# A change to a kernel

A Trainium2 kernel in raw Bass. Each change is traced through the code before it is run; then its result is given, and at the end why.

## The inputs

From the reference program:

~~~python
kernel_name = 'mk_vit_tower_d2_tok_img1024_r4_39a4b9'
~~~

The reference program's inputs, by name, type and shape:

~~~text
x: float32 [32, 3, 96, 96]
L0_tok_W: float32 [256, 768]
L0_tok_b: float32 [256]
L0_attn_wq: float32 [256, 256]
L0_attn_wk: float32 [256, 256]
L0_attn_wv: float32 [256, 256]
L0_attn_wo: float32 [256, 256]
L0_ffn_w1: float32 [1024, 256]
L0_ffn_conv_w: float32 [1024, 1, 3]
L0_ffn_conv_b: float32 [1024]
L0_ffn_w2: float32 [256, 1024]
L1_attn_a_params: float32 [128]
L1_attn_B_w: float32 [256, 256]
L1_attn_C_w: float32 [256, 256]
L1_attn_D: float32 [256]
L1_ffn_W_exp: float32 [256, 1024]
L1_ffn_b_exp: float32 [1024]
L1_ffn_up_weights: float32 [10, 512, 2, 2]
L1_ffn_up_bias: float32 [1024]
L1_ffn_down_weights: float32 [10, 512, 2, 2]
L1_ffn_W_con: float32 [1024, 256]
L1_ffn_b_con: float32 [256]
L1_ffn_down_bias: float32 [256]
~~~

## The kernel

This version passes the check below. Parts that the changes do not touch are left out, as marked.

~~~python
from contextlib import ExitStack
import numpy as np
import concourse.bass as bass
from concourse import mybir
F32 = mybir.dt.float32
BF16 = mybir.dt.bfloat16
I32 = mybir.dt.int32
ALU = mybir.AluOpType
ACT = mybir.ActivationFunctionType
AX_X = mybir.AxisListType.X
P = 128
IMGS, SIDE, PATCH, CH = 32, 96, 16, 3
T = (SIDE // PATCH) ** 2
NTOK = IMGS * T
NT = NTOK // P
D = 256
DC = D // P
IN = PATCH * PATCH * CH
INC = IN // P
H, DK = 16, 16
HID = 1024
HC = HID // P
G = 4
GT = NTOK // G
GI = IMGS // G
QUADS = IMGS // 4
Q0 = T - 32
NEG = -1.0e30
ROUND = 1.5 * 2.0**23
EPS = 1e-5
LOGB = 7
TILES_OF_GROUP = [-(-GT * (g + 1) // P) for g in range(G)]
LN_GROUPS = [(0 if g == 0 else TILES_OF_GROUP[g - 1], TILES_OF_GROUP[g]) for g in range(G)]
HALF_TILES = [TILES_OF_GROUP[1], NT]
TRIPLES = [(c, 3 * k, min(3, 8 - 3 * k)) for c in range(2) for k in range(3)]
BIG = [t for t in TRIPLES if t[2] == 3]
SMALL = [t for t in TRIPLES if t[2] == 2]
def pair_blocks(stage):
    s = 1 << (stage - LOGB)
    return [(p // s * 2 * s + p % s, p // s * 2 * s + p % s + s) for p in range(4)]
def vit_tower(nc, d, out):
    with ExitStack() as ctx:
        def sb(name, shape, dt=F32):
            return ctx.enter_context(nc.sbuf_tensor(name, shape, dt))
        def sem(name):
            return ctx.enter_context(nc.semaphore(name))
        wide = ctx.enter_context(nc.psum_tensor("wide", [P, 4, 512], F32))
        rows = [ctx.enter_context(nc.psum_tensor(f"rows{i}", [P, 512], F32)) for i in range(2)]
        turn = [ctx.enter_context(nc.psum_tensor(f"turn{i}", [P, 512], F32)) for i in range(2)]
# ... lines 50 to 58 left out
        def view(region, start, *shape):
            n = int(np.prod(shape))
            v = region[:, start:start + n]
            if len(shape) == 1:
                return v
            names = "abcd"[:len(shape)]
            return v.rearrange(f"p ({' '.join(names)}) -> p {' '.join(names)}",
                               **{k: s for k, s in zip(names[1:], shape[1:])})
        x_in = view(region_x, 0, NT, INC, P)
        k2 = view(region_x, 0, DC, 2, NTOK)
# ... lines 69 to 75 left out
        qT = view(region_h, 0, DC, NTOK)
        vm = view(region_h, DC * NTOK, DC, IMGS, 3 * T)
# ... lines 78 to 80 left out
        qk_raw = [view(region_r, 0, DC, GT), view(region_r, 576, DC, GT)]
# ... lines 82 to 84 left out
        v_raw = view(region_r, 3456, DC, GT)
        sm = [view(region_r, 576 * i, H, T) for i in range(2)]
        pr = [view(region_r, 1152 + 576 * i, H, T) for i in range(2)]
        on = [view(region_r, 2304 + 256 * i, H, DK) for i in range(2)]
        ptb = [view(region_r, 2816 + 512 * i, 4, P) for i in range(2)]
        pts = [view(region_r, 3840 + 256 * i, 2, P) for i in range(2)]
        oT = xT
# ... lines 92 to 105 left out
        q4 = view(region_w, 0, DC, P)
        p4 = view(region_w, 256, H, 32)
        pt4 = view(region_w, 768, 4, P)
# ... lines 109 to 123 left out
        vbd = [sb(f"vbd{i}", [P, DC, 4, 8 * (DK + 1)]) for i in range(2)]
        vm4 = sb("vm4", [P, DC, 4, P])
        sm4 = sb("sm4", [P, H, 32])
# ... lines 127 to 139 left out
        rec = sb("rec", [P, H])
# ... lines 141 to 144 left out
        def part(n):
            at[0] += n
            return consts[:, at[0] - n:at[0]]
        ident = part(P)
        cos_t, sin_t = part(T), part(T)
        k_mask, v_mask, v4_mask = part(2), part(3), part(4)
        causal, causal4 = part(T), part(32)
        ind3, ind4 = part(8), part(8)
# ... lines 153 to 157 left out
        names = """ld_wtok ld_consts ld_vecs ld_bias ld_qkv ld_w1 ld_w2 ld_ssm ld_wo ld_rows ld_up
# ... lines 159 to 162 left out
            q4_ok sm4_ps vt4_ps vt4_sb pt4_ps pt4_sb o4_ps o4_on ot4_ps ot4_sb vbd_ones
# ... lines 164 to 169 left out
        S = {n: sem(n) for n in names}
        count = {n: 0 for n in names}
        def inc(ins, name):
            count[name] += 1
            ins.then_inc(S[name], 1)
            return count[name]
        block = ctx.enter_context(nc.Block())
        def dve_program(dve):
            tt, ts, stt = dve.tensor_tensor, dve.tensor_scalar, dve.scalar_tensor_tensor
            def step(ins):
                dve.wait_ge(S["dve"], inc(ins, "dve"))
            def stats(j):
                step(dve.bn_stats(stat[:, j % 2, :], h[:, j, :]))
                inc(dve.bn_aggr(mv[:, j, :], stat[:, j % 2, :]), "ln_mv")
            def normalise(s, g):
                lo, hi = LN_GROUPS[g]
                dve.wait_ge(S["ln_rstd"], s * G + g + 1)
                for j in range(lo, hi):
                    inc(ts(u[:, j, :], h[:, j, :], mv[:, j, 0:1], rstd[:, j:j + 1], ALU.subtract, ALU.mult), "ln_x")
            def normalise_behind(s, j):
                for g in range(G - 1):
                    if j == LN_GROUPS[g][1]:
                        normalise(s, g)
# ... lines 193 to 200 left out
            def magnitudes(w, n):
                inc(dve.tensor_reduce(tiny[:, n:n + 1], w, AX_X, ALU.add, apply_absolute_value=True), "w_sum")
# ... lines 203 to 240 left out
            def images(ap):
                return ap.rearrange("p c (i t) -> p (c i) t", t=T)
            for g in range(G):
                cols = slice(g * GT, (g + 1) * GT)
                for a in range(2):
                    i = 2 * g + a
                    dve.wait_ge(S["qk_raw"], i + 1)
                    if i >= 2:
                        dve.wait_ge(S["rope"], i - 1)
# ... lines 250 to 255 left out
                    else:
# ... lines 257 to 260 left out
                        for j in range(2):
                            inc(ts(k2[:, :, j, cols], k_rot, k_mask[:, j:j + 1], None, ALU.mult), "rope_k")
                dve.wait_ge(S["v_raw"], g + 1)
                v4 = v_raw.rearrange("p c (i t) -> p c i t", t=T)
                for r in range(4):
# ... lines 266 to 273 left out
            def softmax(dst, mask, keys):
                for c in range(DC):
                    src = wide[:, :, c * 2 * keys:(c + 1) * 2 * keys].rearrange("p r (j k) -> p r j k", j=2)
                    n = inc(tt(dst[:, 8 * c:8 * c + 8, :].rearrange("p (r j) k -> p r j k", j=2), src,
                               mask.unsqueeze(1).unsqueeze(1).broadcast_to([P, 4, 2, keys]), ALU.add), "sc_sm")
                dve.wait_ge(S["sc_sm"], n)
                step(dve.tensor_reduce(mx[:, :], dst, AX_X, ALU.max))
                inc(tt(dst, dst, mx[:, :].unsqueeze(2).broadcast_to([P, H, keys]), ALU.subtract), "sm_sub")
            def divide(dst, name):
                o = rows[1][:, 0:H * 17].rearrange("p (h e) -> p h e", e=17)
                step(dve.reciprocal(rec[:, :], o[:, :, 16]))
                inc(tt(dst, o[:, :, 0:DK], rec[:, :].unsqueeze(2).broadcast_to([P, H, DK]), ALU.mult), name)
            dve.wait_ge(S["sm4_ps"], 1)
            softmax(sm4[:, :, :], causal4, 32)
            dve.wait_ge(S["o4_ps"], 1)
            divide(on[1], "o4_on")
            for qd in range(QUADS + 1):
                if qd < QUADS:
                    dve.wait_ge(S["sc_ps"], qd + 1)
                    if qd >= 2:
                        dve.wait_ge(S["sm_exp"], qd)
                    softmax(sm[qd % 2], causal, T)
                if qd:
                    dve.wait_ge(S["o_ps"], qd)
                    if qd >= 3:
                        dve.wait_ge(S["ot_ps"], qd - 2)
                    if qd == 2:
                        dve.wait_ge(S["ot4_ps"], 1)
                    divide(on[(qd - 1) % 2], "o_on")
            def quantise(g):
                lo, hi = LN_GROUPS[g]
                normalise(1, g)
                dve.wait_ge(S["ln_x"], NT + hi)
                step(dve.tensor_reduce(q_sc[:, 0, lo:hi], u[:, lo:hi, :], AX_X, ALU.max, apply_absolute_value=True))
                step(ts(q_sc[:, 3, lo:hi], q_sc[:, 0, lo:hi], 1e-5, 1.0 / 127.0, ALU.max, ALU.mult))
                step(dve.reciprocal(q_sc[:, 2, lo:hi], q_sc[:, 3, lo:hi]))
                for j in range(lo, hi):
                    ins = ts(u[:, j, :], u[:, j, :], q_sc[:, 2, j:j + 1], ROUND, ALU.mult, ALU.add)
                step(ins)
                for j in range(lo, hi):
                    if j >= 2:
                        dve.wait_ge(S["xq_ps"], j - 1)
                    inc(ts(xq[j % 2][:, :], u[:, j, :], ROUND + 127.0, ROUND, ALU.min, ALU.subtract), "xq_ok")
# ... lines 317 to 321 left out
            def dequantise(n):
                half, m = divmod(n, HC)
                dve.wait_ge(S["f1_ps"], n + 1)
                if n >= 3:
                    dve.wait_ge(S["f1_y0"], n - 2)
                if m == 0:
                    dve.wait_ge(S["xq_t"], HALF_TILES[half])
                inc(tt(conv_a[n % 3].rearrange("p (q t) -> p q t", q=2), wide[:, 2 * (n % 2):2 * (n % 2) + 2, 0:GT],
                       inv_rows[:, 2 * GT * half:2 * GT * (half + 1)].rearrange("p (q t) -> p q t", q=2), ALU.mult), "f1_a")
            def convolve(n):
                m = n % HC
                a = conv_a[n % 3].rearrange("p (i t) -> p i t", t=T)
                y = conv_y[n % 2].rearrange("p (i t) -> p i t", t=T)
                dve.wait_ge(S["f1_y0"], n + 1)
                step(stt(y[:, :, 1:T], a[:, :, 0:T - 1], cw[:, m, 0:1], y[:, :, 1:T], ALU.mult, ALU.add))
                inc(stt(y[:, :, 0:T - 1], a[:, :, 1:T], cw[:, m, 2:3], y[:, :, 0:T - 1], ALU.mult, ALU.add), "f1_y")
# ... lines 338 to 349 left out
            def token_scale(j):
                dve.wait_ge(S["mx_ps"], j + 1)
                step(dve.tensor_reduce(q_sc[:, 0, j:j + 1], turn[j % 2][:, 0:P], AX_X, ALU.max))
                step(ts(q_sc[:, 5, j:j + 1], q_sc[:, 0, j:j + 1], 1e-5, 1.0 / 127.0, ALU.max, ALU.mult))
                inc(dve.reciprocal(q_sc[:, 4, j:j + 1], q_sc[:, 5, j:j + 1]), "mx_sc")
                inc(ts(q_sc[:, 1, j:j + 1], q_sc[:, 5, j:j + 1], tiny[:, 5:6], None, ALU.mult), "dve")
            def quantise_hidden(j):
                tile = slice(j * P, j * P + P)
                dve.wait_ge(S["ms_sb"], j + 1)
                step(tt(q_tmp[j % 2], h2[:, :, tile], inv_rows[:, tile].unsqueeze(1).broadcast_to([P, HC, P]), ALU.mult))
                inc(ts(hq[:, :, tile], q_tmp[j % 2], ROUND, ROUND, ALU.add, ALU.subtract), "q2_ok")
            def add_projection(j):
                dve.wait_ge(S["f2_ps"], j + 1)
                n = inc(stt(h[:, j, :], rows[j % 2][:, 0:D], q_sc[:, 1, j:j + 1], h[:, j, :], ALU.mult, ALU.add), "f2_h")
                dve.wait_ge(S["f2_h"], n)
                stats(j)
# ... lines 366 to 395 left out
            def across(stage, dst, src, weight):
                blocks = pair_blocks(stage)
                for q, (a, b) in enumerate(blocks):
                    for r, o in enumerate((a, b)):
                        ins = ts(dst[:, o, :], src[:, b, :], weight(q, r, 1), None, ALU.mult)
                step(ins)
                for q, (a, b) in enumerate(blocks):
                    for r, o in enumerate((a, b)):
                        ins = stt(dst[:, o, :], src[:, a, :], weight(q, r, 0), dst[:, o, :], ALU.mult, ALU.add)
                return ins
# ... lines 406 to 411 left out
            def powered(ap, table):
                return ap.unsqueeze(1).broadcast_to([P, table, T])
            def ph(ap):
                return ap.rearrange("p (i t) -> p i t", t=T)
# ... lines 416 to 460 left out
        def _(sp):
# ... lines 462 to 477 left out
            sp.dma_start(con_bias[:, 0, :], d["b_con"].broadcast_to([P, D])).then_inc(S["ld_rows"], 16)
            sp.dma_start(con_bias[:, 1, :], d["down_bias"].broadcast_to([P, D])).then_inc(S["ld_rows"], 16)
            sp.wait_ge(S["ssm_ps"], 8)
            sp.dma_start(up_e, d["w_exp"].rearrange("p (b n) -> p b n", b=HC)).then_inc(S["ld_up"], 16)
            at_f = 0
            for s in range(LOGB):
                n = 16 << s
                q, lo = P >> s, 1 << s
                src = d[f"up{s}"].unsqueeze(1).broadcast_to([q, lo, n])
                sp.dma_start(up_tab[:, at_f:at_f + n], src).then_inc(S["ld_up"], 16)
                at_f += n
            sp.wait_ge(S["f2_ps"], NT)
            sp.dma_start(con_a, d["w_con"].rearrange("p (b n) -> p b n", b=HC)).then_inc(S["ld_con"], 16)
            at_f = 0
            for s in range(LOGB - 1, -1, -1):
                n = 16 << (LOGB - 1 - s)
                hi, q = P >> (s + 1), 2 << s
                src = d[f"down{s}"].unsqueeze(0).broadcast_to([hi, q, n])
                sp.dma_start(down_tab[:, at_f:at_f + n], src).then_inc(S["ld_down"], 16)
                at_f += n
            for j in range(NT):
# ... lines 499 to 502 left out
        def _(pe):
            mm = pe.matmul
            def ln_transposes(s, wait_free):
                for j in range(NT):
                    n = max(s - 1, 0) * NT + j
                    pe.wait_ge(S["ln_x"], s * NT + j + 1)
                    if n >= 2:
                        pe.wait_ge(S["ln_t"], n - 1)
                    for c in range(DC):
                        ins = pe.transpose(turn[n % 2][:, c * P:c * P + P], u[:, j, c * P:c * P + P], ident)
                    inc(ins, "ln_ps")
                    yield j
# ... lines 515 to 542 left out
            for g in range(G):
# ... lines 544 to 547 left out
                for a in range(3):
                    if n >= 2:
                        m = n - 2
                        if m % 3 == 2:
                            pe.wait_ge(S["v_raw"], m // 3 + 1)
                        else:
                            pe.wait_ge(S["qk_raw"], m // 3 * 2 + m % 3 + 1)
                    b = 2 * (n % 2)
                    for c in range(DC):
# ... lines 557 to 561 left out
            pe.wait_ge(S["q4_ok"], 1)
            pe.wait_ge(S["qk_raw"], 2 * G)
            pe.wait_ge(S["v_raw"], G)
            for c in range(DC):
                for r in range(4):
                    strip = slice(32 * r, 32 * r + 32)
                    for o in range(4):
                        keys = k2[strip, c, :, :].rearrange("p j (i t) -> p j i t", t=T)[:, :, 8 * o:8 * o + 8, 0:Q0]
                        ins = mm(wide[32 * o:32 * o + 32, r, c * 64:c * 64 + 64], q4[strip, c, 32 * o:32 * o + 32], keys,
                                 start=c == 0, stop=True, skip_group_check=True)
            inc(ins, "sm4_ps")
            pe.wait_ge(S["v_mask"], G)
            for c in range(DC):
                if c:
                    pe.wait_ge(S["vt4_sb"], c)
                for o in range(4):
                    ins = pe.transpose(rows[0][:, o * P:o * P + P], vm4[:, c, o, :], ident)
                inc(ins, "vt4_ps")
            pe.wait_ge(S["sm_exp"], 1)
            for g4 in range(4):
                ins = pe.transpose(turn[0][:, g4 * P:g4 * P + P], p4[:, 4 * g4:4 * g4 + 4, :], ident)
            inc(ins, "pt4_ps")
            pe.wait_ge(S["pt4_sb"], 1)
            pe.wait_ge(S["vt4_sb"], 2)
            for c in range(DC):
                for g4 in range(2):
                    for o in range(4):
                        ins = mm(rows[1][32 * o:32 * o + 32, c * 136 + g4 * 68:c * 136 + g4 * 68 + 68],
                                 pt4[:, 2 * c + g4, 32 * o:32 * o + 32], vbd[1][:, c, o, g4 * 68:g4 * 68 + 68],
                                 start=c == 0 and g4 == 0, stop=True, skip_group_check=True)
            inc(ins, "o4_ps")
            pe.wait_ge(S["o4_on"], 1)
            for c in range(DC):
                ins = pe.transpose(turn[1][:, c * P:c * P + P], on[1][:, 8 * c:8 * c + 8, :], ident)
            inc(ins, "ot4_ps")
            def scores(qd):
                if qd == 0:
                    pe.wait_ge(S["sc_sm"], 2)
                    pe.wait_ge(S["rope_k"], 2 * G)
                else:
                    pe.wait_ge(S["sc_sm"], 2 * (qd + 1))
                for c in range(DC):
                    for r in range(4):
                        strip = slice(32 * r, 32 * r + 32)
                        for i in range(4):
                            t0 = (4 * qd + i) * T
                            ins = mm(wide[32 * i:32 * i + 32, r, c * 72:c * 72 + 72], qT[strip, c, t0 + Q0:t0 + T],
                                     k2[strip, c, :, t0:t0 + T], start=c == 0, stop=True, skip_group_check=True)
                inc(ins, "sc_ps")
            def out_turn(qd):
                pe.wait_ge(S["o_on"], qd + 1)
                pe.wait_ge(S["pt_sb"], min(qd + 2, QUADS))
                if qd:
                    pe.wait_ge(S["ot_sb"], qd)
                for c in range(DC):
                    ins = pe.transpose(turn[1][:, 256 + c * P:256 + c * P + P], on[qd % 2][:, 8 * c:8 * c + 8, :], ident)
                inc(ins, "ot_ps")
            scores(0)
            for qd in range(QUADS):
                if qd + 1 < QUADS:
                    scores(qd + 1)
                for c in range(DC):
                    n = 2 * qd + c
                    if n:
                        pe.wait_ge(S["vt_sb"], n)
                    else:
                        pe.wait_ge(S["v_mask"], G)
                    for i in range(4):
                        ins = pe.transpose(rows[0][0:3 * T, i * P:i * P + P], vm[:, c, 4 * qd + i, :], ident)
                    inc(ins, "vt_ps")
                pe.wait_ge(S["sm_exp"], qd + 2)
                if qd == 0:
                    pe.wait_ge(S["ot4_sb"], 1)
                else:
                    pe.wait_ge(S["pt_sb"], qd)
                if qd >= 2:
                    pe.wait_ge(S["ot_sb"], qd - 1)
                for m, (c, k, nh) in enumerate(BIG):
                    ins = pe.transpose(turn[0][0:3 * T, m * P:m * P + P], pr[qd % 2][:, 8 * c + k:8 * c + k + nh, :], ident)
                for m, (c, k, nh) in enumerate(SMALL):
                    ins = pe.transpose(turn[1][0:2 * T, m * P:m * P + P], pr[qd % 2][:, 8 * c + k:8 * c + k + nh, :], ident)
                inc(ins, "pt_ps")
                if qd:
                    out_turn(qd - 1)
                pe.wait_ge(S["pt_sb"], qd + 1)
                pe.wait_ge(S["vt_sb"], 2 * qd + 2)
                if qd:
                    pe.wait_ge(S["o_on"], qd)
                else:
                    pe.wait_ge(S["o4_on"], 1)
                first = True
                for c, k, nh in TRIPLES:
                    pt = ptb[qd % 2][:, BIG.index((c, k, nh))] if nh == 3 else pts[qd % 2][:, SMALL.index((c, k, nh))]
                    for i in range(4):
                        ins = mm(rows[1][32 * i:32 * i + 32, c * 136 + k * 17:c * 136 + (k + nh) * 17],
                                 pt[0:nh * T, 32 * i:32 * i + 32], vbd[qd % 2][0:nh * T, c, i, k * 17:(k + nh) * 17],
# ... lines 658 to 660 left out
            out_turn(QUADS - 1)
            pe.wait_ge(S["ld_wo"], 16)
            pe.wait_ge(S["ot4_sb"], 1)
            pe.wait_ge(S["o_on"], QUADS)
            pe.wait_ge(S["vt_sb"], 2 * QUADS)
            for j in range(NT):
                pe.wait_ge(S["ot_sb"], min(QUADS, -(-P * (j + 1) // (4 * T))))
# ... lines 668 to 673 left out
            pe.wait_ge(S["ot_sb"], QUADS)
            for j in range(NT):
# ... lines 676 to 682 left out
                for half in range(2):
# ... lines 684 to 686 left out
                    if half == 0:
                        pe.wait_ge(S["sc_sm"], 2 * (QUADS + 1))
# ... lines 689 to 699 left out
            def hidden_scale(j):
                pe.wait_ge(S["mx_ok"], 1 if (j + 1) * P <= 2 * GT else 2)
                if j == 0:
                    pe.wait_ge(S["xq_t"], NT)
                if j >= 2:
                    pe.wait_ge(S["ms_sb"], j - 1)
                inc(pe.transpose(turn[j % 2][:, 0:P], inv_rows[:, j * P:j * P + P], ident), "mx_ps")
                pe.wait_ge(S["mx_sc"], j + 1)
                inc(mm(turn[j % 2][:, 256:256 + P], q_sc[:, 4, j:j + 1].broadcast_to([P, P]), ident, start=True, stop=True), "ms_ps")
            def project(j):
                pe.wait_ge(S["q2_ok"], j + 1)
                if j >= 2:
                    pe.wait_ge(S["f2_h"], j - 1)
                if j == 0:
                    pe.wait_ge(S["wo_h"], NT)
                for m in range(HC):
                    ins = mm(rows[j % 2][:, 0:D], hq[:, m, j * P:j * P + P], w2q[:, m, :], start=m == 0, stop=m == HC - 1)
                inc(ins, "f2_ps")
# ... lines 718 to 756 left out
            def back(lo, hi):
                for j in range(lo, hi):
                    pe.wait_ge(S["spec_ok"], -(-P * (j + 1) // GT))
                    if j >= 2:
                        pe.wait_ge(S["cf_h"], j - 1)
                    for c in range(2):
                        ins = mm(rows[j % 2][:, 0:D], spec[:, c, j * P:j * P + P], cf[:, c, :], start=c == 0, stop=c == 1)
                    inc(ins, "cf_ps")
# ... lines 765 to 793 left out
            for j in range(NT):
                pe.wait_ge(S["up_g"], HC if (j + 1) * P <= 2 * GT else 2 * HC)
                if j >= 2:
                    pe.wait_ge(S["dn_o"], j - 1)
# ... lines 798 to 801 left out
        def _(act):
            def ln_evacuate(s):
                for j in range(NT):
                    n = max(s - 1, 0) * NT + j
                    act.wait_ge(S["ln_ps"], n + 1)
                    inc(act.activation(xT[:, :, j * P:j * P + P], turn[n % 2][:, 0:D].rearrange("p (c t) -> p c t", c=DC), ACT.Copy), "ln_t")
                    yield j
# ... lines 809 to 816 left out
            for g in range(G):
# ... lines 818 to 820 left out
                for a in range(3):
# ... lines 822 to 829 left out
                    else:
                        if g:
                            act.wait_ge(S["v_mask"], g)
                        inc(act.activation(v_raw, src, ACT.Copy), "v_raw")
                    n += 1
            def values4(c):
                act.wait_ge(S["vt4_ps"], c + 1)
                act.wait_ge(S["vbd_ones"], 2)
                inc(act.activation(vbd[1][:, c, :, :].rearrange("p o (h e) -> p o h e", e=17)[:, :, :, 0:16],
                                   rows[0][:, :].rearrange("p (o h e) -> p o h e", o=4, e=16), ACT.Copy), "vt4_sb")
            values4(0)
            values4(1)
            act.wait_ge(S["sm_sub"], 1)
            inc(act.activation(p4, sm4[:, :, :], ACT.Exp, scale=DK ** -0.5), "sm_exp")
            act.wait_ge(S["pt4_ps"], 1)
            inc(act.activation(pt4, turn[0][:, :].rearrange("p (g t) -> p g t", g=4), ACT.Copy), "pt4_sb")
            act.wait_ge(S["ot4_ps"], 1)
            inc(act.activation(oT[:, :, :].rearrange("p c (i t) -> p c i t", t=T)[:, :, :, 0:Q0],
                               turn[1][:, 0:D].rearrange("p (c i t) -> p c i t", c=DC, t=Q0), ACT.Copy), "ot4_sb")
            def exponent(qd):
                act.wait_ge(S["sm_sub"], qd + 2)
                if qd >= 2:
                    act.wait_ge(S["pt_ps"], qd - 1)
                inc(act.activation(pr[qd % 2], sm[qd % 2], ACT.Exp, scale=DK ** -0.5), "sm_exp")
            def out_evacuate(qd):
                act.wait_ge(S["ot_ps"], qd + 1)
                inc(act.activation(oT[:, :, 4 * qd * T:4 * (qd + 1) * T].rearrange("p c (i t) -> p c i t", t=T)[:, :, :, Q0:T],
                                   turn[1][:, 256:512].rearrange("p (c i t) -> p c i t", c=DC, t=32), ACT.Copy), "ot_sb")
            exponent(0)
            for qd in range(QUADS):
                for c in range(DC):
                    act.wait_ge(S["vt_ps"], 2 * qd + c + 1)
                    if qd == 1:
                        act.wait_ge(S["vbd_ones"], 3)
                    if qd == 0:
                        act.wait_ge(S["vbd_ones"], 2)
                    if qd >= 2:
                        act.wait_ge(S["o_ps"], qd - 1)
                    inc(act.activation(vbd[qd % 2][0:3 * T, c, :, :].rearrange("p o (h e) -> p o h e", e=17)[:, :, :, 0:16],
                                       rows[0][0:3 * T, :].rearrange("p (o h e) -> p o h e", o=4, e=16), ACT.Copy), "vt_sb")
                act.wait_ge(S["pt_ps"], qd + 1)
                if qd >= 2:
                    act.wait_ge(S["o_ps"], qd - 1)
                act.activation(ptb[qd % 2][0:3 * T], turn[0][0:3 * T, :].rearrange("p (g t) -> p g t", g=4), ACT.Copy)
                inc(act.activation(pts[qd % 2][0:2 * T], turn[1][0:2 * T, 0:256].rearrange("p (g t) -> p g t", g=2), ACT.Copy), "pt_sb")
                if qd + 1 < QUADS:
                    exponent(qd + 1)
                if qd:
                    out_evacuate(qd - 1)
            out_evacuate(QUADS - 1)
            def conv(n):
                m = n % HC
                act.wait_ge(S["f1_a"], n + 1)
                if n >= 2:
                    act.wait_ge(S["f1_h2"], n - 1)
                act.wait_ge(S["w_ok"], 3)
                inc(act.activation(conv_y[n % 2], conv_a[n % 3], ACT.Identity, bias=conv_b[:, m:m + 1], scale=cw[:, m, 1:2]), "f1_y0")
            def silu(n):
                half, m = divmod(n, HC)
                act.wait_ge(S["f1_y"], n + 1)
                inc(act.activation(h2[:, m, 2 * GT * half:2 * GT * (half + 1)], conv_y[n % 2], ACT.Silu), "f1_h2")
# ... lines 891 to 938 left out
        def _(pool):
            inc(pool.memset(ones[:, :], 1.0), "ones_ok")
            inc(pool.memset(half_neg[:, :], -0.5), "pool")
            inc(pool.memset(scan_mask[:, :], 1.0), "pool")
            pool.wait_ge(S["pool"], 2)
            inc(pool.memset(scan_mask[:, :].rearrange("p (i t) -> p i t", t=T)[:, :, 0:1], 0.0), "mask_ok")
            pool.wait_ge(S["ld_consts"], 16)
            inc(pool.tensor_copy(identb[:, :], ident), "idb_ok")
            def indicators(buf, ind):
                v = buf[:, :, :, :].rearrange("p c o (h e) -> p (c o) h e", e=17)
                return pool.tensor_copy(v[:, :, :, 16], ind.unsqueeze(1).broadcast_to([P, 8, 8]))
            inc(indicators(vbd[0], ind3), "vbd_ones")
            inc(indicators(vbd[1], ind4), "vbd_ones")
            def deviations(s):
                for g, (lo, hi) in enumerate(LN_GROUPS):
                    pool.wait_ge(S["ln_mv"], s * NT + hi)
                    n = inc(pool.tensor_scalar(rs[:, 0, lo:hi], mv[:, lo:hi, 1], EPS, None, ALU.add), "pool")
                    pool.wait_ge(S["pool"], n)
                    inc(pool.tensor_tensor(rstd[:, lo:hi], rs[:, 0, lo:hi], half_neg[:, lo:hi], ALU.pow), "ln_rstd")
            deviations(0)
            for i in range(2 * G):
                pool.wait_ge(S["qk_raw"], i + 1)
                if i >= 2:
                    pool.wait_ge(S["rope"], i - 1)
                inc(pool.tensor_tensor(qk_cos[i % 2].rearrange("p c (i t) -> p (c i) t", t=T),
                                       qk_raw[i % 2].rearrange("p c (i t) -> p (c i) t", t=T),
                                       cos_t.unsqueeze(1).broadcast_to([P, 2 * GI, T]), ALU.mult), "qk_cos")
            pool.wait_ge(S["o4_ps"], 1)
            inc(indicators(vbd[1], ind3), "vbd_ones")
            pool.wait_ge(S["ld_rows"], 48)
            inc(pool.tensor_tensor(con_bias[:, 0, :], con_bias[:, 0, :], con_bias[:, 1, :], ALU.add), "pool")
            deviations(1)
            deviations(2)
            for j in range(NT):
                pool.wait_ge(S["ln_x"], 2 * NT + j + 1)
                n = inc(pool.tensor_tensor(skip[:, j % 2, :], u[:, j, :], d_row[:, :], ALU.mult), "du_in")
                pool.wait_ge(S["du_in"], n)
                inc(pool.tensor_tensor(h[:, j, :], h[:, j, :], skip[:, j % 2, :], ALU.add), "du_ok")
            def ph(ap):
                return ap.rearrange("p (i t) -> p i t", t=T)
            for g in range(G):
                t0, t1, t2 = ssm_t[3 * (g % 2):3 * (g % 2) + 3]
                pool.wait_ge(S["scan_ok"], g + 1)
                pool.tensor_tensor(ph(t1[:, 0]), ph(t2[:, 1]), powers_d[:, 1, :].unsqueeze(1).broadcast_to([P, GI, T]), ALU.mult)
                inc(pool.tensor_tensor(ph(t1[:, 1]), ph(t2[:, 0]), powers_d[:, 0, :].unsqueeze(1).broadcast_to([P, GI, T]), ALU.mult), "bwd_b")
            deviations(3)
            for j in range(NT):
                pool.wait_ge(S["ln_x"], 3 * NT + j + 1)
                inc(pool.tensor_tensor(h[:, j, :], h[:, j, :], con_bias[:, 0, :], ALU.add), "hb_ok")
def chunked(w):
    k, n = w.shape
    return np.ascontiguousarray(w.reshape(k // P, P, n).transpose(1, 0, 2).reshape(P, -1))
# ... lines 991 to 1001 left out
    causal = np.where(k[None] <= row[:, None], 0.0, NEG)
    same = key32[None] // Q0 == octet_row[:, None] // Q0
    causal4 = np.where(same & (key32[None] % Q0 <= octet_row[:, None] % Q0), 0.0, NEG)
# ... lines 1005 to 1018 left out
    scale = np.full(D, 2.0 / D)
    scale[[0, P]] = 1.0 / D
# ... lines 1021 to 1061 left out
def kernel(**inputs):
    import concourse.bacc as bacc
    from concourse.bass_utils import run_bass_kernel_spmd
    nc = bacc.Bacc("TRN2", target_bir_lowering=False, num_devices=1)
    arrays = lay_out(inputs)
    d = {k: nc.dram_tensor(f"in_{k}", v.shape, mybir.dt.from_np(v.dtype), kind="ExternalInput").ap() for k, v in arrays.items()}
    out = nc.dram_tensor("out", (NTOK, D), F32, kind="ExternalOutput").ap()
    vit_tower(nc, d, out)
    r = run_bass_kernel_spmd(nc, [{f"in_{k}": v for k, v in arrays.items()}], core_ids=[0])
    return r.results[0]["out"].reshape(IMGS, T, D)
~~~

## The check

Each version is built for the chip and then run in the instruction-level simulator with its race detector on. The run must end, and the outputs must be finite and agree with the reference within bounds. A version can fail by a data race, a semaphore race, a deadlock, NaN or inf, wrong values, a read of memory that it has not written, or a refusal by the build. The simulator fills memory that was never written with NaN and refuses most reads of bytes that still belong to an earlier tile. The race detector takes semaphore waits and drains, with what follows from them, as order. Queue order serves between TensorE's matmuls and transposes, except in the row-tile case below; on another engine it does not order a compute instruction's write after an earlier compute instruction's read, whatever the distance. It also counts as data races, when nothing orders them, two engines on one PSUM bank and 32-partition quadrant, reads included; two matmuls from different row tiles of one tiling mode into one bank and quadrant; and two Pool instructions in which different Q7 cores both read or both write the same 16 partitions, the cores being counted from each operand's start partition. A wait on an engine's compute instruction covers its earlier compute instructions. Most reads of SBUF or PSUM bytes last written under another tensor's name are refused, padding included.

## Change 1, to the kernel above

~~~diff
--- before.py
+++ after.py
@@ -35,6 +35,7 @@
 TRIPLES = [(c, 3 * k, min(3, 8 - 3 * k)) for c in range(2) for k in range(3)]
 BIG = [t for t in TRIPLES if t[2] == 3]
 SMALL = [t for t in TRIPLES if t[2] == 2]
+STEPS = QUADS + 1
 def pair_blocks(stage):
     s = 1 << (stage - LOGB)
     return [(p // s * 2 * s + p % s, p // s * 2 * s + p % s + s) for p in range(4)]
@@ -160,7 +161,7 @@
             dve act pool
             tok_ps tok_h ln_mv ln_rstd qk_swapped rope hb_ok ln_x ln_ps ln_t qkv_ps qk_raw v_raw qk_cos rope_q rope_k v_mask
             sc_ps sc_sm sm_max sm_sub sm_exp vt_ps vt_sb pt_ps pt_sb o_ps o_on ot_ps ot_sb
-            q4_ok sm4_ps vt4_ps vt4_sb pt4_ps pt4_sb o4_ps o4_on ot4_ps ot4_sb vbd_ones
+            q4_ok vbd_ones
             wo_ps wo_h xq_ok xq_ps xq_t f1_ps f1_a f1_y0 f1_y f1_h2 mx_ok mx_ps mx_sc ms_ps ms_sb
             q2_ok f2_ps f2_h du_ok fb_ps fwd_g scan_ok bwd_a bwd_b spec_ok cf_ps cf_h
             up_ps up_g dn_ps dn_o
@@ -271,35 +272,31 @@
             dve.wait_ge(S["rope"], 2 * G)
             inc(dve.tensor_copy(q4[:, :, :].rearrange("p c (i t) -> p c i t", t=Q0),
                                 qT[:, :, :].rearrange("p c (i t) -> p c i t", t=T)[:, :, :, 0:Q0]), "q4_ok")
-            def softmax(dst, mask, keys):
+            def softmax(n):
+                dst, mask, keys = (sm[n % 2], causal, T) if n else (sm4[:, :, :], causal4, 32)
+                dve.wait_ge(S["sc_ps"], n + 1)
+                if n >= 3:
+                    dve.wait_ge(S["sm_exp"], n - 1)
                 for c in range(DC):
                     src = wide[:, :, c * 2 * keys:(c + 1) * 2 * keys].rearrange("p r (j k) -> p r j k", j=2)
-                    n = inc(tt(dst[:, 8 * c:8 * c + 8, :].rearrange("p (r j) k -> p r j k", j=2), src,
+                    k = inc(tt(dst[:, 8 * c:8 * c + 8, :].rearrange("p (r j) k -> p r j k", j=2), src,
                                mask.unsqueeze(1).unsqueeze(1).broadcast_to([P, 4, 2, keys]), ALU.add), "sc_sm")
-                dve.wait_ge(S["sc_sm"], n)
+                dve.wait_ge(S["sc_sm"], k)
                 step(dve.tensor_reduce(mx[:, :], dst, AX_X, ALU.max))
                 inc(tt(dst, dst, mx[:, :].unsqueeze(2).broadcast_to([P, H, keys]), ALU.subtract), "sm_sub")
-            def divide(dst, name):
+            def divide(n):
                 o = rows[1][:, 0:H * 17].rearrange("p (h e) -> p h e", e=17)
+                dve.wait_ge(S["o_ps"], n + 1)
+                if n >= 2:
+                    dve.wait_ge(S["ot_ps"], n - 1)
                 step(dve.reciprocal(rec[:, :], o[:, :, 16]))
-                inc(tt(dst, o[:, :, 0:DK], rec[:, :].unsqueeze(2).broadcast_to([P, H, DK]), ALU.mult), name)
-            dve.wait_ge(S["sm4_ps"], 1)
-            softmax(sm4[:, :, :], causal4, 32)
-            dve.wait_ge(S["o4_ps"], 1)
-            divide(on[1], "o4_on")
-            for qd in range(QUADS + 1):
-                if qd < QUADS:
-                    dve.wait_ge(S["sc_ps"], qd + 1)
-                    if qd >= 2:
-                        dve.wait_ge(S["sm_exp"], qd)
-                    softmax(sm[qd % 2], causal, T)
-                if qd:
-                    dve.wait_ge(S["o_ps"], qd)
-                    if qd >= 3:
-                        dve.wait_ge(S["ot_ps"], qd - 2)
-                    if qd == 2:
-                        dve.wait_ge(S["ot4_ps"], 1)
-                    divide(on[(qd - 1) % 2], "o_on")
+                inc(tt(on[n % 2], o[:, :, 0:DK], rec[:, :].unsqueeze(2).broadcast_to([P, H, DK]), ALU.mult), "o_on")
+            softmax(0)
+            softmax(1)
+            for n in range(STEPS):
+                if n + 2 < STEPS:
+                    softmax(n + 2)
+                divide(n)
             def quantise(g):
                 lo, hi = LN_GROUPS[g]
                 normalise(1, g)
@@ -559,119 +556,109 @@
                                      start=k == 0, stop=k == DC - 1)
                     inc(ins, "qkv_ps")
                     n += 1
-            pe.wait_ge(S["q4_ok"], 1)
-            pe.wait_ge(S["qk_raw"], 2 * G)
-            pe.wait_ge(S["v_raw"], G)
-            for c in range(DC):
-                for r in range(4):
-                    strip = slice(32 * r, 32 * r + 32)
-                    for o in range(4):
-                        keys = k2[strip, c, :, :].rearrange("p j (i t) -> p j i t", t=T)[:, :, 8 * o:8 * o + 8, 0:Q0]
-                        ins = mm(wide[32 * o:32 * o + 32, r, c * 64:c * 64 + 64], q4[strip, c, 32 * o:32 * o + 32], keys,
-                                 start=c == 0, stop=True, skip_group_check=True)
-            inc(ins, "sm4_ps")
-            pe.wait_ge(S["v_mask"], G)
-            for c in range(DC):
-                if c:
-                    pe.wait_ge(S["vt4_sb"], c)
-                for o in range(4):
-                    ins = pe.transpose(rows[0][:, o * P:o * P + P], vm4[:, c, o, :], ident)
-                inc(ins, "vt4_ps")
-            pe.wait_ge(S["sm_exp"], 1)
-            for g4 in range(4):
-                ins = pe.transpose(turn[0][:, g4 * P:g4 * P + P], p4[:, 4 * g4:4 * g4 + 4, :], ident)
-            inc(ins, "pt4_ps")
-            pe.wait_ge(S["pt4_sb"], 1)
-            pe.wait_ge(S["vt4_sb"], 2)
-            for c in range(DC):
-                for g4 in range(2):
-                    for o in range(4):
-                        ins = mm(rows[1][32 * o:32 * o + 32, c * 136 + g4 * 68:c * 136 + g4 * 68 + 68],
-                                 pt4[:, 2 * c + g4, 32 * o:32 * o + 32], vbd[1][:, c, o, g4 * 68:g4 * 68 + 68],
-                                 start=c == 0 and g4 == 0, stop=True, skip_group_check=True)
-            inc(ins, "o4_ps")
-            pe.wait_ge(S["o4_on"], 1)
-            for c in range(DC):
-                ins = pe.transpose(turn[1][:, c * P:c * P + P], on[1][:, 8 * c:8 * c + 8, :], ident)
-            inc(ins, "ot4_ps")
-            def scores(qd):
-                if qd == 0:
-                    pe.wait_ge(S["sc_sm"], 2)
+            def scores(n):
+                if n == 0:
+                    pe.wait_ge(S["q4_ok"], 1)
                     pe.wait_ge(S["rope_k"], 2 * G)
+                    pe.wait_ge(S["qk_raw"], 2 * G)
+                    pe.wait_ge(S["v_raw"], G)
                 else:
-                    pe.wait_ge(S["sc_sm"], 2 * (qd + 1))
+                    pe.wait_ge(S["sc_sm"], 2 * n)
                 for c in range(DC):
                     for r in range(4):
                         strip = slice(32 * r, 32 * r + 32)
                         for i in range(4):
-                            t0 = (4 * qd + i) * T
-                            ins = mm(wide[32 * i:32 * i + 32, r, c * 72:c * 72 + 72], qT[strip, c, t0 + Q0:t0 + T],
-                                     k2[strip, c, :, t0:t0 + T], start=c == 0, stop=True, skip_group_check=True)
+                            rows_i = slice(32 * i, 32 * i + 32)
+                            if n == 0:
+                                keys = k2[strip, c, :, :].rearrange("p j (i t) -> p j i t", t=T)[:, :, 8 * i:8 * i + 8, 0:Q0]
+                                ins = mm(wide[rows_i, r, c * 64:c * 64 + 64], q4[strip, c, rows_i], keys,
+                                         start=c == 0, stop=True, skip_group_check=True)
+                            else:
+                                t0 = (4 * (n - 1) + i) * T
+                                ins = mm(wide[rows_i, r, c * 72:c * 72 + 72], qT[strip, c, t0 + Q0:t0 + T],
+                                         k2[strip, c, :, t0:t0 + T], start=c == 0, stop=True, skip_group_check=True)
                 inc(ins, "sc_ps")
-            def out_turn(qd):
-                pe.wait_ge(S["o_on"], qd + 1)
-                pe.wait_ge(S["pt_sb"], min(qd + 2, QUADS))
-                if qd:
-                    pe.wait_ge(S["ot_sb"], qd)
-                for c in range(DC):
-                    ins = pe.transpose(turn[1][:, 256 + c * P:256 + c * P + P], on[qd % 2][:, 8 * c:8 * c + 8, :], ident)
-                inc(ins, "ot_ps")
-            scores(0)
-            for qd in range(QUADS):
-                if qd + 1 < QUADS:
-                    scores(qd + 1)
-                for c in range(DC):
-                    n = 2 * qd + c
-                    if n:
-                        pe.wait_ge(S["vt_sb"], n)
+            def value_turn(n, c):
+                pe.wait_ge(S["v_mask"], G)
+                if 2 * n + c:
+                    pe.wait_ge(S["vt_sb"], 2 * n + c)
+                for i in range(4):
+                    if n == 0:
+                        ins = pe.transpose(rows[0][:, i * P:i * P + P], vm4[:, c, i, :], ident)
                     else:
-                        pe.wait_ge(S["v_mask"], G)
+                        ins = pe.transpose(rows[0][0:3 * T, i * P:i * P + P], vm[:, c, 4 * (n - 1) + i, :], ident)
+                inc(ins, "vt_ps")
+            def weight_turn(n):
+                pe.wait_ge(S["sm_exp"], n + 1)
+                if n:
+                    pe.wait_ge(S["pt_sb"], n)
+                if n >= 3:
+                    pe.wait_ge(S["ot_sb"], n - 2)
+                if n == 0:
+                    for m in range(4):
+                        ins = pe.transpose(turn[0][:, m * P:m * P + P], p4[:, 4 * m:4 * m + 4, :], ident)
+                else:
+                    for m, (c, k, nh) in enumerate(BIG):
+                        ins = pe.transpose(turn[0][0:3 * T, m * P:m * P + P], pr[n % 2][:, 8 * c + k:8 * c + k + nh, :], ident)
+                    for m, (c, k, nh) in enumerate(SMALL):
+                        ins = pe.transpose(turn[1][0:2 * T, m * P:m * P + P], pr[n % 2][:, 8 * c + k:8 * c + k + nh, :], ident)
+                inc(ins, "pt_ps")
+            def weigh(n):
+                pe.wait_ge(S["pt_sb"], n + 1)
+                pe.wait_ge(S["vt_sb"], 2 * n + 2)
+                pe.wait_ge(S["vbd_ones"], 3 if n == 2 else 2)
+                if n:
+                    pe.wait_ge(S["o_on"], n)
+                first = True
+                for c, k, nh in [(c, 4 * k, 4) for c in range(DC) for k in range(2)] if n == 0 else TRIPLES:
                     for i in range(4):
-                        ins = pe.transpose(rows[0][0:3 * T, i * P:i * P + P], vm[:, c, 4 * qd + i, :], ident)
-                    inc(ins, "vt_ps")
-                pe.wait_ge(S["sm_exp"], qd + 2)
-                if qd == 0:
-                    pe.wait_ge(S["ot4_sb"], 1)
-                else:
-                    pe.wait_ge(S["pt_sb"], qd)
-                if qd >= 2:
-                    pe.wait_ge(S["ot_sb"], qd - 1)
-                for m, (c, k, nh) in enumerate(BIG):
-                    ins = pe.transpose(turn[0][0:3 * T, m * P:m * P + P], pr[qd % 2][:, 8 * c + k:8 * c + k + nh, :], ident)
-                for m, (c, k, nh) in enumerate(SMALL):
-                    ins = pe.transpose(turn[1][0:2 * T, m * P:m * P + P], pr[qd % 2][:, 8 * c + k:8 * c + k + nh, :], ident)
-                inc(ins, "pt_ps")
-                if qd:
-                    out_turn(qd - 1)
-                pe.wait_ge(S["pt_sb"], qd + 1)
-                pe.wait_ge(S["vt_sb"], 2 * qd + 2)
-                if qd:
-                    pe.wait_ge(S["o_on"], qd)
-                else:
-                    pe.wait_ge(S["o4_on"], 1)
-                first = True
-                for c, k, nh in TRIPLES:
-                    pt = ptb[qd % 2][:, BIG.index((c, k, nh))] if nh == 3 else pts[qd % 2][:, SMALL.index((c, k, nh))]
-                    for i in range(4):
-                        ins = mm(rows[1][32 * i:32 * i + 32, c * 136 + k * 17:c * 136 + (k + nh) * 17],
-                                 pt[0:nh * T, 32 * i:32 * i + 32], vbd[qd % 2][0:nh * T, c, i, k * 17:(k + nh) * 17],
+                        if n == 0:
+                            pt = pt4[:, 2 * c + k // 4, 32 * i:32 * i + 32]
+                            values = vbd[0][:, c, i, k * 17:(k + nh) * 17]
+                        else:
+                            pt = ptb[n % 2][:, BIG.index((c, k, nh))] if nh == 3 else pts[n % 2][:, SMALL.index((c, k, nh))]
+                            pt = pt[0:nh * T, 32 * i:32 * i + 32]
+                            values = vbd[n % 2][0:nh * T, c, i, k * 17:(k + nh) * 17]
+                        ins = mm(rows[1][32 * i:32 * i + 32, c * 136 + k * 17:c * 136 + (k + nh) * 17], pt, values,
                                  start=first, stop=True, skip_group_check=True)
                     first = False
                 inc(ins, "o_ps")
-            out_turn(QUADS - 1)
+            def out_turn(n):
+                pe.wait_ge(S["o_on"], n + 1)
+                pe.wait_ge(S["pt_sb"], min(n + 2, STEPS))
+                if n:
+                    pe.wait_ge(S["ot_sb"], n)
+                for c in range(DC):
+                    ins = pe.transpose(turn[1][:, 256 + c * P:256 + c * P + P], on[n % 2][:, 8 * c:8 * c + 8, :], ident)
+                inc(ins, "ot_ps")
+            scores(0)
+            value_turn(0, 0)
+            scores(1)
+            value_turn(0, 1)
+            for n in range(STEPS):
+                weight_turn(n)
+                if n + 2 < STEPS:
+                    scores(n + 2)
+                if n + 1 < STEPS:
+                    value_turn(n + 1, 0)
+                weigh(n)
+                if n + 1 < STEPS:
+                    value_turn(n + 1, 1)
+                if n:
+                    out_turn(n - 1)
+            out_turn(STEPS - 1)
             pe.wait_ge(S["ld_wo"], 16)
-            pe.wait_ge(S["ot4_sb"], 1)
-            pe.wait_ge(S["o_on"], QUADS)
-            pe.wait_ge(S["vt_sb"], 2 * QUADS)
-            for j in range(NT):
-                pe.wait_ge(S["ot_sb"], min(QUADS, -(-P * (j + 1) // (4 * T))))
+            pe.wait_ge(S["o_on"], STEPS)
+            pe.wait_ge(S["vt_sb"], 2 * STEPS)
+            for j in range(NT):
+                pe.wait_ge(S["ot_sb"], 1 + -(-P * (j + 1) // (4 * T)))
                 if j >= 2:
                     pe.wait_ge(S["wo_h"], j - 1)
                 for c in range(DC):
                     ins = mm(rows[j % 2][:, 0:D], oT[:, c, j * P:j * P + P], w_o[:, c, :], start=c == 0, stop=c == DC - 1)
                 inc(ins, "wo_ps")
             pe.wait_ge(S["idb_ok"], 1)
-            pe.wait_ge(S["ot_sb"], QUADS)
+            pe.wait_ge(S["ot_sb"], STEPS)
             for j in range(NT):
                 pe.wait_ge(S["xq_ok"], j + 1)
                 if j >= 2:
@@ -685,7 +672,7 @@
                         continue
                     pe.wait_ge(S["xq_t"], HALF_TILES[half])
                     if half == 0:
-                        pe.wait_ge(S["sc_sm"], 2 * (QUADS + 1))
+                        pe.wait_ge(S["sc_sm"], 2 * STEPS)
                         pe.wait_ge(S["w_ok"], 2)
                     for m in range(HC):
                         n = half * HC + m
@@ -832,51 +819,50 @@
                             act.wait_ge(S["v_mask"], g)
                         inc(act.activation(v_raw, src, ACT.Copy), "v_raw")
                     n += 1
-            def values4(c):
-                act.wait_ge(S["vt4_ps"], c + 1)
-                act.wait_ge(S["vbd_ones"], 2)
-                inc(act.activation(vbd[1][:, c, :, :].rearrange("p o (h e) -> p o h e", e=17)[:, :, :, 0:16],
-                                   rows[0][:, :].rearrange("p (o h e) -> p o h e", o=4, e=16), ACT.Copy), "vt4_sb")
-            values4(0)
-            values4(1)
-            act.wait_ge(S["sm_sub"], 1)
-            inc(act.activation(p4, sm4[:, :, :], ACT.Exp, scale=DK ** -0.5), "sm_exp")
-            act.wait_ge(S["pt4_ps"], 1)
-            inc(act.activation(pt4, turn[0][:, :].rearrange("p (g t) -> p g t", g=4), ACT.Copy), "pt4_sb")
-            act.wait_ge(S["ot4_ps"], 1)
-            inc(act.activation(oT[:, :, :].rearrange("p c (i t) -> p c i t", t=T)[:, :, :, 0:Q0],
-                               turn[1][:, 0:D].rearrange("p (c i t) -> p c i t", c=DC, t=Q0), ACT.Copy), "ot4_sb")
-            def exponent(qd):
-                act.wait_ge(S["sm_sub"], qd + 2)
-                if qd >= 2:
-                    act.wait_ge(S["pt_ps"], qd - 1)
-                inc(act.activation(pr[qd % 2], sm[qd % 2], ACT.Exp, scale=DK ** -0.5), "sm_exp")
-            def out_evacuate(qd):
-                act.wait_ge(S["ot_ps"], qd + 1)
-                inc(act.activation(oT[:, :, 4 * qd * T:4 * (qd + 1) * T].rearrange("p c (i t) -> p c i t", t=T)[:, :, :, Q0:T],
-                                   turn[1][:, 256:512].rearrange("p (c i t) -> p c i t", c=DC, t=32), ACT.Copy), "ot_sb")
+            def values(n, c):
+                keys = 3 * T if n else P
+                act.wait_ge(S["vt_ps"], 2 * n + c + 1)
+                act.wait_ge(S["vbd_ones"], 3 if n == 2 else 2)
+                if n >= 2:
+                    act.wait_ge(S["o_ps"], n - 1)
+                inc(act.activation(vbd[n % 2][0:keys, c, :, :].rearrange("p o (h e) -> p o h e", e=17)[:, :, :, 0:16],
+                                   rows[0][0:keys, :].rearrange("p (o h e) -> p o h e", o=4, e=16), ACT.Copy), "vt_sb")
+            def exponent(n):
+                act.wait_ge(S["sm_sub"], n + 1)
+                if n >= 3:
+                    act.wait_ge(S["pt_ps"], n - 1)
+                if n:
+                    inc(act.activation(pr[n % 2], sm[n % 2], ACT.Exp, scale=DK ** -0.5), "sm_exp")
+                else:
+                    inc(act.activation(p4, sm4[:, :, :], ACT.Exp, scale=DK ** -0.5), "sm_exp")
+            def weights(n):
+                act.wait_ge(S["pt_ps"], n + 1)
+                if n == 0:
+                    inc(act.activation(pt4, turn[0][:, :].rearrange("p (g t) -> p g t", g=4), ACT.Copy), "pt_sb")
+                    return
+                if n >= 3:
+                    act.wait_ge(S["o_ps"], n - 1)
+                act.activation(ptb[n % 2][0:3 * T], turn[0][0:3 * T, :].rearrange("p (g t) -> p g t", g=4), ACT.Copy)
+                inc(act.activation(pts[n % 2][0:2 * T], turn[1][0:2 * T, 0:256].rearrange("p (g t) -> p g t", g=2), ACT.Copy), "pt_sb")
+            def out_evacuate(n):
+                act.wait_ge(S["ot_ps"], n + 1)
+                if n:
+                    dst = oT[:, :, 4 * (n - 1) * T:4 * n * T].rearrange("p c (i t) -> p c i t", t=T)[:, :, :, Q0:T]
+                else:
+                    dst = oT[:, :, :].rearrange("p c (i t) -> p c i t", t=T)[:, :, :, 0:Q0]
+                inc(act.activation(dst, turn[1][:, 256:512].rearrange("p (c i t) -> p c i t", c=DC, t=32 if n else Q0), ACT.Copy), "ot_sb")
+            values(0, 0)
             exponent(0)
-            for qd in range(QUADS):
-                for c in range(DC):
-                    act.wait_ge(S["vt_ps"], 2 * qd + c + 1)
-                    if qd == 1:
-                        act.wait_ge(S["vbd_ones"], 3)
-                    if qd == 0:
-                        act.wait_ge(S["vbd_ones"], 2)
-                    if qd >= 2:
-                        act.wait_ge(S["o_ps"], qd - 1)
-                    inc(act.activation(vbd[qd % 2][0:3 * T, c, :, :].rearrange("p o (h e) -> p o h e", e=17)[:, :, :, 0:16],
-                                       rows[0][0:3 * T, :].rearrange("p (o h e) -> p o h e", o=4, e=16), ACT.Copy), "vt_sb")
-                act.wait_ge(S["pt_ps"], qd + 1)
-                if qd >= 2:
-                    act.wait_ge(S["o_ps"], qd - 1)
-                act.activation(ptb[qd % 2][0:3 * T], turn[0][0:3 * T, :].rearrange("p (g t) -> p g t", g=4), ACT.Copy)
-                inc(act.activation(pts[qd % 2][0:2 * T], turn[1][0:2 * T, 0:256].rearrange("p (g t) -> p g t", g=2), ACT.Copy), "pt_sb")
-                if qd + 1 < QUADS:
-                    exponent(qd + 1)
-                if qd:
-                    out_evacuate(qd - 1)
-            out_evacuate(QUADS - 1)
+            values(0, 1)
+            for n in range(STEPS):
+                weights(n)
+                if n + 1 < STEPS:
+                    exponent(n + 1)
+                    values(n + 1, 0)
+                    values(n + 1, 1)
+                if n:
+                    out_evacuate(n - 1)
+            out_evacuate(STEPS - 1)
             def conv(n):
                 m = n % HC
                 act.wait_ge(S["f1_a"], n + 1)
@@ -947,8 +933,8 @@
             def indicators(buf, ind):
                 v = buf[:, :, :, :].rearrange("p c o (h e) -> p (c o) h e", e=17)
                 return pool.tensor_copy(v[:, :, :, 16], ind.unsqueeze(1).broadcast_to([P, 8, 8]))
-            inc(indicators(vbd[0], ind3), "vbd_ones")
-            inc(indicators(vbd[1], ind4), "vbd_ones")
+            inc(indicators(vbd[0], ind4), "vbd_ones")
+            inc(indicators(vbd[1], ind3), "vbd_ones")
             def deviations(s):
                 for g, (lo, hi) in enumerate(LN_GROUPS):
                     pool.wait_ge(S["ln_mv"], s * NT + hi)
@@ -963,8 +949,8 @@
                 inc(pool.tensor_tensor(qk_cos[i % 2].rearrange("p c (i t) -> p (c i) t", t=T),
                                        qk_raw[i % 2].rearrange("p c (i t) -> p (c i) t", t=T),
                                        cos_t.unsqueeze(1).broadcast_to([P, 2 * GI, T]), ALU.mult), "qk_cos")
-            pool.wait_ge(S["o4_ps"], 1)
-            inc(indicators(vbd[1], ind3), "vbd_ones")
+            pool.wait_ge(S["o_ps"], 1)
+            inc(indicators(vbd[0], ind3), "vbd_ones")
             pool.wait_ge(S["ld_rows"], 48)
             inc(pool.tensor_tensor(con_bias[:, 0, :], con_bias[:, 0, :], con_bias[:, 1, :], ALU.add), "pool")
             deviations(1)
~~~

### Trace

1. Hunks in order.
   - `STEPS = 9`. The separate first-step semaphores go; only `q4_ok` and `vbd_ones` stay.
   - DVE: `softmax(n)` and `divide(n)` carry their own waits on `sc_ps`, `sm_exp`, `o_ps`, `ot_ps`. Buffers are `sm4`, `sm`, `mx`, `rec`, `on`, `wide`, `rows[1]`. Two softmaxes run ahead.
   - PE: `scores`, `value_turn`, `weight_turn`, `weigh`, `out_turn` over `wide`, `rows[0]`, `turn[0]`, `turn[1]`, `rows[1]`. Step 0 is the former four-row part. Tail waits use `STEPS`.
   - ACT: `values`, `exponent`, `weights`, `out_evacuate`, with `vbd`, `p4`, `pr`, `pt4`, `ptb`, `pts`, `oT`.
   - Pool: `vbd[0]` gets `ind4`, `vbd[1]` gets `ind3`; after `o_ps` 1, `vbd[0]` gets `ind3`.

2. `wide`: can scores overwrite rows still being read? `scores(n)` waits `sc_sm >= 2n`, and each softmax adds 2, so scores(1) needs 2, scores(5) needs 10, scores(8) needs 16, which are the reads of softmax n-1. `softmax(n)` waits `sc_ps >= n + 1`. Row strip r writes only bank r, so different row tiles never share a bank. `start=c == 0` clears each bank and quadrant before c=1 overwrites columns 64 or 72 onward. Closed.

3. `sm`, `mx`: softmax(3) rewrites `sm[1]` after `sm_exp >= 2`, which is exponent(1). softmax(8) waits 7, which is exponent(6). softmax(2) is the first use of `sm[0]`. The `mx` rewrite comes behind the wait `S["sc_sm"], k`, which covers the earlier subtract. Closed.

4. `rec`, `on`, `rows[1]`: `divide(n)` waits `o_ps >= n + 1`, and `weigh(n)` first waits `o_on >= n`, so the previous multiply has finished with `rec` and the bank. `on[n % 2]` is rewritten after `ot_ps >= n - 1`: divide(2) needs out_turn(0), divide(8) needs out_turn(6). Closed by these counts.

5. `rows[0]` and `vbd`: `value_turn(n, c)` waits `vt_sb >= 2n + c`, exactly all earlier evacuations. (0,0) has `v_mask` 4. values(2,c) waits `o_ps` 1 and `vbd_ones` 3, values(8,c) waits `o_ps` 7, which is weigh(6). The third indicator copy waits `o_ps >= 1`, so weigh(0) has read the `ind4` column; weigh(2) waits `vbd_ones` 3. weigh(0) reads `vbd[0]` on 128 partitions, filled with `keys = P`. Its columns, c*136 + 0 or 68, equal the old g4 ones. Closed.

6. `pr`, `ptb`, `pts`: exponent(3) waits `pt_ps` 2, the turn that read `pr[1]`. weights(3) waits `o_ps` 2, which is weigh(1). weights(1) overlays part of `v_raw` with `ptb[1]` (3328 to 3840), but `pt_ps` 2 follows the `v_mask` 4 wait on PE. `pt4` is written once. Closed.

7. Is there a deadlock? The PE order is scores(0), value(0,0), scores(1), value(0,1), then weight_turn(0), scores(2), value(1,0), weigh(0), value(1,1).
   - ACT runs values(0,0), exponent(0), values(0,1), weights(0), exponent(1), values(1,0), values(1,1). Value(1,1) needs `vt_sb` 3, given by values(1,0), which needs only `vt_ps` 3 from value(1,0).
   - DVE softmax(2) needs scores(2), issued before weigh(0); divide(0) follows.
   - In trip 1, value(2,1) needs `vt_sb` 5, given by values(2,0), which needs `o_ps` 1 and Pool's third increment, both behind weigh(0) only.
   - out_turn(7) in the last trip needs `o_on` 8 and `pt_sb` 9, both given. No cycle.

8. `turn[1]` has two users: weight_turn's SMALL transposes write columns 0 to 255, and out_turn writes 256 to 511. Both share one bank. `out_turn(n)` waits `pt_sb >= n + 2`, so out_turn(0), issued at the end of trip 1, waits 2, the copies of weights(1). That direction closes.

9. The other direction: does weight_turn wait for the evacuation of every out_turn already issued? Before `weight_turn(n)` the PE queue holds out_turn(0) to out_turn(n-2), that is n-1 of them. The wait is:
   `if n >= 3: pe.wait_ge(S["ot_sb"], n - 2)`.
   The old text had `if qd >= 2` with `qd - 1`, also with out_turn(0) to out_turn(qd-2) issued. The new count is one short, and n=2 has no `ot_sb` wait at all.

10. Could another wait cover it at n=2? PE ends trip 1 with out_turn(0) (`ot_ps` 1), then goes to weight_turn(2), which waits `sm_exp` 3 and `pt_sb` 2. ACT in trip 1 runs weights(1), exponent(2), values(2,0), values(2,1), out_evacuate(0). `pt_sb` 2 comes from weights(1) and `sm_exp` 3 from exponent(2), both earlier in ACT's queue than out_evacuate(0). value(2,1), before out_turn(0), only needs `vt_sb` 5, also earlier. No DVE or Pool wait on this path consumes `ot_sb`. So ACT's read of `turn[1][:, 256:512]` and PE's write of `turn[1][0:72, 0:256]` are unordered.

11. Does a middle trip repair it? weight_turn(5) waits `ot_sb` 3, while out_turn(3) has been issued and its evacuation would be count 4; its `sm_exp` 6 and `pt_sb` 5 again precede out_evacuate(3) on ACT. weight_turn(8) waits 6 where 7 was needed. The same gap persists. The columns are disjoint, but the Trainium skill's PSUM page says two engines on one bank and 32-partition quadrant collide whatever the columns, reads by ScalarE included. Quadrants 0 to 2 are shared.

12. The tail: wo matmul j=0 waits `ot_sb` 2, j=8 waits 1 + 8 = 9, matching nine evacuations; `vt_sb` 18 and `o_on` 9 free both `rows` banks. `sc_sm` 18 frees `wide`. Closed. The lines left out hold hidden waits of other phases, and the verdict does not rest on them.

13. Weighing: one fault, the missing order between out_evacuate(n-2) and weight_turn(n), first at n=2. The detector goes by semaphore order, so it should be reported on any schedule. Everything else closes. Forecast: a data race as a PSUM bank conflict on `turn[1]`.

Verdict before the run: it fails with a data race (chance of passing: 4 in 100).

### Result

The version failed with a data race.

~~~text
PsumBankConflict: PSUM bank conflict (core 0): Activation READ(turn1) and the earlier PE WRITE(turn1) both use PSUM bank 7, partitions 0-31, and nothing orders them: the earlier instruction is PE instruction #340 and engine Activation is only synchronized with PE instructions through #334.
Prior Instruction I-1608 :  PE Matmult out=[dt.float32@turn1_set+128:[[512, 72], [1, 128]]] in=[dt.float32@consts_set:[[293, 128], [1, 128]], dt.float32@region_r_set+1656:[[4608, 128], [1, 72]]] start_tensor_calc=True stop_tensor_calc=True is_transpose=True tile_size=(128, 128) tile_position=(0, 0)  update:S[pt_ps]++1
Current Instruction I-2887 : ACT Activation wait:S[ot_ps]>=1 out=[dt.float32@xT_set:[[2304, 128], [36, 64], [1, 4]]] in=[dt.float32@turn1_set+256:[[512, 128], [1, 256]], 0, 1, 0] func=ActivationFunctionType.Copy  update:S[ot_sb]++1
~~~

## Trying a fix

Step 9 found this fault, and steps 10 and 11 exclude other cover. PE instruction #340, I-1608 (`pt_ps`), is the last of six transposes in `weight_turn(2)`, reading `pr[0]`. Activation I-2887 is `out_evacuate(0)`, ordered only through #334, the end of `out_turn(0)`. The repair is `ot_sb` at least n - 1 from n = 2.

~~~diff
--- before.py
+++ after.py
@@ -593,6 +593,6 @@
                 if n:
                     pe.wait_ge(S["pt_sb"], n)
-                if n >= 3:
-                    pe.wait_ge(S["ot_sb"], n - 2)
+                if n >= 2:
+                    pe.wait_ge(S["ot_sb"], n - 1)
                 if n == 0:
                     for m in range(4):
~~~

Before `weight_turn(n)`, the latest issued reader of `turn[1]` is `out_evacuate(n - 2)`, whose count is n - 1, so the wait now closes the bank. The new risk is a deadlock. ACT reaches that evacuation after `values(n, 1)`, which needs `value_turn(n, 1)`, and `out_turn(n - 2)` comes after that; PE issues both in trip n - 1, before the wait. No cycle appears. A second fault hidden by the first, perhaps in overlays on left-out lines, is the remaining doubt. Chance of passing: 90 in 100.

The patched version passed the check.

The run confirms that `ot_sb` n - 1 from n = 2 orders the bank, with no deadlock or second fault that the check finds; the patched version was not run on a chip. The patch cures the fault. It gives up the overlap of `weight_turn(n)` with `out_evacuate(n - 2)`. The BIG transposes write only `turn[0]`, so the wait could stand just before the SMALL loop.

## Why change 1 failed

The deciding rule, in the check's text and the Trainium skill's PSUM page, is that two engines on one bank and quadrant collide, disjoint columns included. Before the change, `if qd >= 2` with `ot_sb` at least qd - 1 counted each evacuation due before the SMALL transposes. The page reports error 1004 and wrong reads, so a chip would be harmed when the accesses overlap in time.

The trace in hindsight. The forecast was right. Step 9 decided it ("The new count is one short, and n=2 has no `ot_sb` wait at all") and step 10 named the very pair in the message.

Small false words, none affecting the finding:
- Step 7: `values(1,0)` "needs only `vt_ps` 3"; it also waits `vbd_ones` 2.
- Step 7: Pool's third increment is "behind weigh(0) only"; it also follows Pool's eight `qk_cos` trips, with their `qk_raw` and `rope` waits.
- Step 8: "`out_turn(n)` waits `pt_sb >= n + 2`"; for n=8 `min(n + 2, STEPS)` gives 9.
- Step 10: `value(2,1)` "only needs `vt_sb` 5"; it also waits `v_mask` 4.

The patched version's pass bears out the closures of steps 2 to 8 and 12, for the check only.

To carry over. When a software pipeline is re-indexed and two uses share a PSUM bank and 32-partition quadrant, whatever their columns, count how many turns PE has issued before each write and see that the waits order the other engine's read of each of them before that write, from the first trip where one exists.
